# One decoder layer: self-attention, top-54 cross-attention and gated feed-forward network

A Trainium2 kernel in Tile, and a series of changes to it. Each change is traced through the code, then its result is given.

The kernel runs one decoder layer over two batches: self-attention with scaled weight codes, cross-attention whose softmax keeps the 54 largest scores of each row, and a gated feed-forward network with layer normalisation. Most large matrix products go through `seven`, which forms a 2 by 2 block product from seven TensorE products, two PSUM tags `r` and `z`, and operand sums that `combine_a`, `combine_b`, `sums_a` and `sums_b` prepare on VectorE or GpSimd. Nearly all of the SBUF in use belongs to pool `sb`, in which every tag has one slot as large as its largest tile, so a new tile on a tag waits until the previous tile has had its last access. Generators such as `clips`, `combine_mem` and `turn_weights` are stepped inside the loops of `up`, so that batch 1's cross-attention is prepared while batch 0's feed-forward runs. Tracked accesses to tiles generate all semaphores.

## The inputs

The reference program's inputs, by name, type and shape:

~~~text
x: float32 [2, 512, 512]
ctx_2048: float32 [2, 1024, 512]
L0_attn_wq_codes: float32 [512, 2048]
L0_attn_wq_scales: float32 [16, 2048]
L0_attn_bq: float32 [2048]
L0_attn_wk_codes: float32 [512, 2048]
L0_attn_wk_scales: float32 [16, 2048]
L0_attn_bk: float32 [2048]
L0_attn_wv_codes: float32 [512, 2048]
L0_attn_wv_scales: float32 [16, 2048]
L0_attn_bv: float32 [2048]
L0_attn_wo_codes: float32 [2048, 512]
L0_attn_wo_scales: float32 [64, 512]
L0_attn_bo: float32 [512]
L0_xattn_W_qkv: float32 [1536, 512]
L0_xattn_W_o: float32 [512, 512]
L0_xattn_beta_q: float32 []
L0_xattn_beta_k: float32 []
L0_xattn_gate: float32 []
L0_xattn_log_tau: float32 []
L0_ffn_w_gate_up: float32 [4096, 512]
L0_ffn_w_down: float32 [512, 2048]
~~~

## The kernel

This version passes the check below.

~~~python
import math
from contextlib import ExitStack
from itertools import chain
import concourse.bass as bass
import concourse.tile as tile
from concourse import mybir
from concourse.masks import make_identity
from concourse._compat import with_exitstack
F32 = mybir.dt.float32
AF = mybir.ActivationFunctionType
ALU = mybir.AluOpType
AX = mybir.AxisListType
PSUM = bass.MemoryType.PSUM
P = 128
EPS = 1e-5
CLIP_K = 54
LOWEST = -3.4e38
@with_exitstack
def decoder_layer(
    ctx: ExitStack,
    tc: tile.TileContext,
    x: bass.AP,
    xT: bass.AP,
    mem: bass.AP,
    memT: bass.AP,
    wqk: bass.AP,
    wqk_s: bass.AP,
    bqkv: bass.AP,
    wv: bass.AP,
    wv_s: bass.AP,
    wo: bass.AP,
    wo_s: bass.AP,
    bo: bass.AP,
    xwq: bass.AP,
    xwo: bass.AP,
    wgu: bass.AP,
    wdn: bass.AP,
    out: bass.AP,
):
    nc = tc.nc
    B, S, D = x.shape
    M = mem.shape[1]
    H = wqk.shape[0]
    KD = D // P
    NT = S // P
    NK = M // P
    NI = wgu.shape[0]
    BLK = 32
    NB = P // BLK
    GH = 4
    GW = GH * P
    NG = H // GH
    HK, HS, HD = KD // 2, S // 2, D // 2
    HSCALE = 1.0 / math.sqrt(P)
    const = ctx.enter_context(tc.tile_pool(name="const", bufs=1))
    small = ctx.enter_context(tc.tile_pool(name="small", bufs=6))
    sb = ctx.enter_context(tc.tile_pool(name="sb", bufs=1))
    ps = ctx.enter_context(tc.tile_pool(name="ps", bufs=2, space=PSUM))
    def bank(tag, name):
        return ps.tile([P, 512], F32, tag=tag, name=name)
    def double(name, shape=(2, 512)):
        return ps.tile([P, *shape], F32, tag="z", name=name)
    def place(tag, shape, name):
        return sb.tile([P, *shape], F32, tag=tag, name=name)
    ident = const.tile([P, P], F32, name="ident")
    make_identity(nc, ident)
    eps = const.tile([P, 1], F32, name="eps")
    nc.vector.memset(eps, EPS)
    bqkv_sb = const.tile([P, 3 * H + 4], F32, name="bqkv_sb")
    bq_sb, bk_sb, bv_sb = (bqkv_sb[:, n * H : (n + 1) * H] for n in range(3))
    cs = bqkv_sb[:, 3 * H :]
    coef = const.tile([P, 1], F32, name="coef")
    ALEFT = lambda a, c: {1: a[0], 2: a[1], 3: c[3], 4: a[3], 5: c[0], 6: c[1], 7: c[2]}
    BRIGHT = lambda b, c: {1: b[0], 2: b[2], 3: b[3], 4: c[3], 5: c[0], 6: c[1], 7: c[2]}
    def combine_a(eng, a, c):
        a00, a01, a10, a11 = a
        c = [c[:, n] for n in range(4)]
        eng.tensor_tensor(c[0], a10, a11, ALU.add)
        eng.tensor_tensor(c[1], c[0], a00, ALU.subtract)
        eng.tensor_tensor(c[2], a00, a10, ALU.subtract)
        eng.tensor_tensor(c[3], a01, c[1], ALU.subtract)
        return ALEFT(a, c)
    def combine_b(eng, b, c):
        b00, b01, b10, b11 = b
        c = [c[:, n] for n in range(4)]
        eng.tensor_tensor(c[0], b01, b00, ALU.subtract)
        eng.tensor_tensor(c[1], b11, c[0], ALU.subtract)
        eng.tensor_tensor(c[2], b11, b01, ALU.subtract)
        eng.tensor_tensor(c[3], b10, c[1], ALU.subtract)
        return BRIGHT(b, c)
    def blocks(w):
        k, n = w.shape[1] // 2, w.shape[2] // 2
        return w[:, :k, :n], w[:, :k, n:], w[:, k:, :n], w[:, k:, n:]
    def blocks_t(w):
        a00, a10, a01, a11 = blocks(w)
        return a00, a01, a10, a11
    def blocks_pair(w):
        k = w.shape[1] // 2
        return w[:, :k, 0, :], w[:, k:, 0, :], w[:, :k, 1, :], w[:, k:, 1, :]
    def sums_a(eng, a, c, steps):
        for n, w in enumerate(steps):
            a00, a01, a10, a11 = (f[:, w] for f in a)
            eng.tensor_tensor(c[0][n], a10, a11, ALU.add)
            eng.tensor_tensor(c[1][n], c[0][n], a00, ALU.subtract)
            yield
            eng.tensor_tensor(a10, a00, a10, ALU.subtract)
            eng.tensor_tensor(c[2][n], a01, c[1][n], ALU.subtract)
            yield
    def sums_b(eng, b, c):
        b00, b01, b10, b11 = b
        eng.tensor_tensor(c[0], b01, b00, ALU.subtract)
        eng.tensor_tensor(c[1], b11, c[0], ALU.subtract)
        eng.tensor_tensor(b01, b11, b01, ALU.subtract)
        eng.tensor_tensor(c[2], b10, c[1], ALU.subtract)
        return BRIGHT(b, (c[0], c[1], b01, c[2]))
    def chunks(f):
        return f if isinstance(f, list) else [f[:, k, :] for k in range(f.shape[1])]
    open_product = []
    seven_count = [0]
    def close():
        if open_product:
            open_product.pop()()
    def seven(name, stat, mov, cols, on_second, on_first, bias=(0.0, 0.0), late=False):
        n = seven_count[0] % 2
        seven_count[0] += 1
        r = bank("r", f"r{name}")[:, :HS]
        z = double(f"z{name}", (4, HS))
        u = place(f"u{n}", (3, HS), f"u{name}")
        def product(i, o, start=True):
            left, right = chunks(stat[i]), chunks(mov[i])
            for k in range(len(left)):
                nc.tensor.matmul(
                    o,
                    left[k][:, cols],
                    right[k],
                    start=start and k == 0,
                    stop=k == len(left) - 1,
                    skip_group_check=not start,
                )
        def keep(i, at):
            nc.scalar.activation(u[:, i, :], r, AF.Identity, bias=at)
        if late:
            product(2, z[:, 1, :])
        product(1, r)
        keep(0, bias[0])
        if not late:
            product(2, z[:, 1, :])
        product(5, z[:, 2, :])
        product(6, r, False)
        keep(1, bias[0])
        close()
        product(7, r, False)
        keep(2, bias[1])
        product(4, z[:, 0, :])
        on_second(z[:, 0::2, :], u[:, 2:3, :].to_broadcast([P, 2, HS]))
        def rest():
            product(3, z[:, 2, :], False)
            on_first(z[:, 1:3, :], u[:, 0:2, :])
        open_product.append(rest)
    res, rb, xts, xcs = {}, {}, {}, {}
    def load_xT(b):
        xt = place(f"xT{b}", (KD, S), f"x0T{b}")
        for n in range(2):
            nc.sync.dma_start(
                out=xt[:, n * HK : (n + 1) * HK, :],
                in_=xT[b, n * HD : (n + 1) * HD, :].rearrange("(k p) s -> p k s", p=P),
            )
        xts[b] = xt
    def combine_x(eng, b, name):
        xcs[b] = combine_b(eng, blocks(xts[b]), place(f"xc{b}", (4, HK, HS), f"{name}c{b}"))
    def load_residual():
        bo_sb = place("mt", (D,), "bo_sb")
        nc.sync.dma_start(out=bo_sb, in_=bo.to_broadcast([P, D]))
        for b in range(B):
            rb[b] = place(f"res{b}", (NT, D), f"res{b}")
            nc.sync.dma_start(out=rb[b], in_=x[b].rearrange("(t p) d -> p t d", p=P))
            for t in range(NT):
                res[b, t] = rb[b][:, t, :]
                nc.gpsimd.tensor_tensor(res[b, t], res[b, t], bo_sb, ALU.add)
    def load_const():
        nc.sync.dma_start(out=bqkv_sb, in_=bqkv)
    def coefficient():
        alpha = const.tile([P, 1], F32, name="alpha")
        nc.scalar.activation(alpha, cs[:, 2:3], AF.Exp, scale=-1.0)
        tau = const.tile([P, 1], F32, name="tau")
        nc.scalar.activation(tau, cs[:, 3:4], AF.Exp)
        beta = const.tile([P, 1], F32, name="beta")
        nc.vector.tensor_scalar_add(alpha, alpha, 1.0)
        nc.vector.reciprocal(alpha, alpha)
        nc.vector.tensor_mul(coef, alpha, cs[:, 0:1])
        nc.vector.tensor_scalar(beta, alpha, -1.0, 1.0, ALU.mult, ALU.add)
        nc.vector.tensor_mul(beta, beta, cs[:, 1:2])
        nc.vector.tensor_add(coef, coef, beta)
        nc.vector.tensor_scalar_mul(coef, coef, D**-0.5)
        nc.vector.tensor_mul(coef, coef, tau)
    def transpose_tokens(b, name):
        xt = place(f"xT{b}", (KD, S), f"{name}{b}")
        pts2 = [double(f"{name}ps{b}_{n}") for n in range(HK)]
        pt = [pts2[k // 2][:, k % 2, :] for k in range(KD)]
        for t in range(NT):
            for k in range(KD):
                nc.tensor.transpose(
                    pt[k][:, t * P : (t + 1) * P], res[b, t][:, k * P : (k + 1) * P], ident
                )
        for k in range(KD):
            if k % 2:
                nc.scalar.copy(xt[:, k, :], pt[k])
            else:
                nc.vector.tensor_copy(xt[:, k, :], pt[k])
        xts[b] = xt
    def turn(tiles, kc, tmps, dests, order=None):
        tg = NT // len(tmps)
        for g, tmp in zip(order or range(len(tmps)), tmps):
            for n in range(tg):
                nc.vector.transpose(
                    tmp[:, :, :, n, :].rearrange("p n k c -> p k n c"),
                    tiles[g * tg + n].rearrange("p (k n a) -> p k n a", n=NB, a=BLK),
                )
            for i in range(NB):
                for n in range(NB):
                    nc.sync.dma_start(
                        out=dests[i][n * BLK : (n + 1) * BLK, g, :, :],
                        in_=tmp[i * BLK : (i + 1) * BLK, n, :, :, :].rearrange("a k t c -> a k (t c)"),
                    )
            yield
    def turn_x(b, tmp, tag, name):
        xt = place(tag, (NB, KD, P), f"{name}{b}")
        for _ in turn(
            [res[b, t] for t in range(NT)],
            KD,
            [place(tmp, (NB, KD, NT, BLK), f"{name}t{b}")],
            [xt[:, i : i + 1, :, :] for i in range(NB)],
        ):
            pass
        xts[b] = xt
    def combine_turned(eng, b, tag, name):
        x4 = [
            xts[b][:, 2 * h : 2 * h + 2, k * HK : (k + 1) * HK, :].rearrange("p i k c -> p k i c")
            for k in range(2)
            for h in range(2)
        ]
        xcs[b] = combine_b(eng, x4, place(tag, (4, HK, 2, P), f"{name}c{b}"))
    def in_order(a):
        return a.rearrange("p (t i c) -> p i t c", t=NT, i=NB)
    def turned(a):
        return a.rearrange("p (i t c) -> p i t c", t=NT, i=NB)
    def layernorm(b, name):
        mv = small.tile([P, NT, 2], F32, tag="mv", name=f"mv{name}{b}")
        for t in range(NT):
            st = small.tile([P, 6], F32, tag="st", name=f"st{name}{b}_{t}")
            nc.vector.bn_stats(st, res[b, t])
            nc.vector.bn_aggr(mv[:, t, :], st)
        sd = small.tile([P, NT], F32, tag="sd", name=f"sd{name}{b}")
        nc.scalar.activation(sd, mv[:, :, 1], AF.Sqrt, bias=eps)
        nc.vector.reciprocal(sd, sd)
        nb = small.tile([P, NT], F32, tag="nb", name=f"nb{name}{b}")
        nc.vector.scalar_tensor_tensor(nb, mv[:, :, 0], -1.0, sd, ALU.mult, ALU.mult)
        for t in range(NT):
            r = res[b, t]
            nc.scalar.activation(
                r, r, AF.Identity, bias=nb[:, t : t + 1], scale=sd[:, t : t + 1]
            )
    half_m = M // 2
    mems, memTs, xw, qts, sts, ats = {}, {}, {}, {}, {}, {}
    def load_memT(b):
        if b == 0:
            mt = place("mt", (KD, M), "memT0")
            nc.sync.dma_start(out=mt, in_=memT[b].rearrange("(k p) m -> p k m", p=P))
            memTs[b] = [mt[:, :HK, :], mt[:, HK:, :]]
        else:
            memTs[b] = []
            for n in range(2):
                mt = place(f"tq{n}", (HK, M), f"memT1_{n}")
                nc.sync.dma_start(
                    out=mt,
                    in_=memT[b, n * HD : (n + 1) * HD, :].rearrange("(k p) m -> p k m", p=P),
                )
                memTs[b].append(mt)
    def load_mem(b):
        if b == 0:
            mt = place("mt", (NK, D), "mem0")
            nc.sync.dma_start(out=mt, in_=mem[b].rearrange("(k p) f -> p k f", p=P))
            mems[b] = [mt[:, : NK // 2, :], mt[:, NK // 2 :, :]]
        else:
            mems[b] = []
            for n in range(2):
                mt = place(f"pt{n}", (NK // 2, D), f"mem1_{n}")
                nc.sync.dma_start(
                    out=mt,
                    in_=mem[b, n * half_m : (n + 1) * half_m, :].rearrange("(k p) f -> p k f", p=P),
                )
                mems[b].append(mt)
    def load_xw(name, w, tag, b=0):
        xw[name] = place(tag, (KD, D), f"{name}{b}")
        nc.sync.dma_start(out=xw[name], in_=w.rearrange("(k p) f -> p k f", p=P))
    def xquery(b, is_turned=True):
        qt = place(f"xc{b}", (KD, S), f"qt{b}")
        for m in range(KD):
            pq = bank("r", f"xq{b}_{m}")
            for k in range(KD):
                nc.tensor.matmul(
                    pq,
                    xw["wq"][:, k, m * P : (m + 1) * P],
                    xts[b][:, :, k, :] if is_turned else xts[b][:, k, :],
                    start=(k == 0),
                    stop=(k == KD - 1),
                )
            if is_turned:
                nc.scalar.copy(in_order(qt[:, m, :]), turned(pq))
            else:
                nc.scalar.copy(qt[:, m, :], pq)
        qts[b] = qt
    def put(dst, z, u, is_turned=True):
        if not is_turned:
            nc.vector.tensor_add(dst.rearrange("p (h s) -> p h s", h=2), z, u)
            return
        o = in_order(dst)
        for h in range(2):
            nc.vector.tensor_add(
                o[:, 2 * h : 2 * h + 2],
                *(f[:, h, :].rearrange("p (i t c) -> p i t c", t=NT, i=NB // 2) for f in (z, u)),
            )
    def seven_xquery(b, w_tag, q_tag, c_tags):
        w = xw["wq"]
        for k in range(KD):
            nc.scalar.activation(w[:, k, :], w[:, k, :], AF.Copy, scale=coef)
        wc = combine_a(nc.gpsimd, blocks_t(w), place(w_tag, (4, HK, HD), f"wqc{b}"))
        qt = place(q_tag, (KD, S), f"qt{b}")
        q4 = blocks_t(qt)
        c12 = place(c_tags[0], (2, HK, HS), f"qc{b}_12")
        c4 = place(c_tags[1], (HK, HS), f"qc{b}_4")
        for m in range(HK):
            def second(z, u, m=m):
                put(qt[:, HK + m, :], z, u)
            def first(z, u, m=m):
                put(qt[:, m, :], z, u)
                c = [c12[:, 0, m : m + 1]], [c12[:, 1, m : m + 1]], [c4[:, m : m + 1]]
                for _ in sums_a(nc.vector, q4, c, [slice(m, m + 1)]):
                    pass
            seven(f"xq{b}_{m}", wc, xcs[b], slice(m * P, (m + 1) * P), second, first)
        close()
        qts[b] = ALEFT(q4, (c12[:, 0], c12[:, 1], q4[2], c4))
    def combine_memT(b, tags):
        mts = []
        t4 = place(tags[2], (2, HK, HS), f"mT{b}_4")
        for n in range(2):
            g = slice(n * S, (n + 1) * S)
            b4 = [f[:, :, g][:, :, h] for f in memTs[b] for h in (slice(0, HS), slice(HS, S))]
            t12 = place(tags[n], (2, HK, HS), f"mT{b}_{n}")
            mts.append(sums_b(nc.gpsimd, b4, (t12[:, 0], t12[:, 1], t4[:, n])))
        memTs[b] = mts
    def seven_xscores(b):
        for s in range(NT // 2):
            for n in range(2):
                def add(z, u, s=s, n=n, h=1):
                    o = sts[b, 2 * h + s][:, n * S : (n + 1) * S]
                    put(o, z, u, False)
                seven(
                    f"xs{b}_{s}_{n}",
                    qts[b],
                    memTs[b][n],
                    slice(s * P, (s + 1) * P),
                    add,
                    lambda z, u, add=add: add(z, u, h=0),
                    late=s == 0 and n == 0,
                )
        close()
    def score_tiles(b, tags):
        t = 0
        for tag, n in tags:
            sti = place(tag, (n, M), f"s{b}_{t}")
            for k in range(n):
                sts[b, t] = sti[:, k, :]
                t += 1
    def xscores(b, t):
        s = sts[b, t]
        sc = double(f"xs{b}_{t}", (M,))
        for half in range(2):
            cols = slice(half * half_m, (half + 1) * half_m)
            for k in range(KD):
                nc.tensor.matmul(
                    sc[:, cols],
                    qts[b][:, k, t * P : (t + 1) * P],
                    memTs[b][k // HK][:, k % HK, cols],
                    start=(k == 0),
                    stop=(k == KD - 1),
                )
            nc.scalar.activation(s[:, cols], sc[:, cols], AF.Copy, scale=coef)
    def clip(b, t, tag):
        s = sts[b, t]
        top = small.tile([P, 8], F32, tag="top", name=f"top{b}_{t}")
        nc.vector.max(top, s)
        mx = small.tile([P, 1], F32, tag="mx", name=f"mx{b}_{t}")
        nc.vector.tensor_scalar_mul(mx, top[:, 0:1], -1.0)
        work = place(tag, (M,), f"work{b}_{t}")
        src = s
        for r in range((CLIP_K - 1) // 8):
            nc.vector.match_replace(work, top, src, LOWEST)
            src = work
            top = small.tile([P, 8], F32, tag="top", name=f"top{b}_{t}_{r}")
            nc.vector.max(top, work)
            yield
        at = (CLIP_K - 1) % 8
        e = work
        nc.scalar.activation(e, s, AF.Exp, bias=mx)
        sm = small.tile([P, 1], F32, tag="xsm", name=f"xsm{b}_{t}")
        nc.vector.scalar_tensor_tensor(
            s, s, top[:, at : at + 1], e, ALU.is_ge, ALU.mult, accum_out=sm
        )
        nc.vector.reciprocal(sm, sm)
        nc.scalar.activation(s, s, AF.Copy, scale=sm)
        yield
    def clips(b, tags):
        for n, t in enumerate(range(NT) if b == 0 else (0, 2, 1, 3)):
            yield from clip(b, t, tags[n % len(tags)])
    def turn_weights(b, tmps, tags):
        tg = NT // len(tmps)
        at = [
            place(tag, (NB // 2 * len(tmps), NK, tg * BLK), f"at{b}_{n}")
            for n, tag in enumerate(tags)
        ]
        ats[b] = [
            a[:, :, k : k + NK // 2, :].rearrange("p i k c -> p k i c")
            for k in (0, NK // 2)
            for a in at
        ]
        dests = [at[i // 2][:, i % 2 * len(tmps) : (i % 2 + 1) * len(tmps), :, :] for i in range(NB)]
        shaped = (place(tag, (NB, NK, tg, BLK), f"att{b}_{n}") for n, tag in enumerate(tmps))
        yield from turn([sts[b, t] for t in range(NT)], NK, list(shaped), dests, (0, 2, 1, 3))
    def transpose_weights(b, tags):
        at = []
        for k in range(NK):
            if k % (NK // 2) == 0:
                ath = place(tags[k // (NK // 2)], (NK // 2, S), f"at{b}_{k}")
                at.append(ath)
            if k % 2 == 0:
                trs = double(f"atr{b}_{k}")
            tr = trs[:, k % 2, :]
            for t in range(NT):
                nc.tensor.transpose(
                    tr[:, t * P : (t + 1) * P], sts[b, t][:, k * P : (k + 1) * P], ident
                )
            nc.scalar.copy(ath[:, k % (NK // 2), :], tr)
        ats[b] = [a[:, :, h] for a in at for h in (slice(0, HS), slice(HS, S))]
    def combine_mem(b, tags):
        hk = NK // 2
        a4 = [f[:, :, h] for f in mems[b] for h in (slice(0, HD), slice(HD, D))]
        a4 = a4[0], a4[2], a4[1], a4[3]
        c1, c2 = (place(tags[n], (hk, HD), f"mc{b}_{n}") for n in range(2))
        c4 = [place(tag, (hk // 2, HD), f"mc{b}_{tag}") for tag in tags[2:]] if len(tags) > 3 else None
        if c4 is None:
            t = place(tags[2], (hk, HD), f"mc{b}_2")
            c4 = [t[:, : hk // 2], t[:, hk // 2 :]]
        steps = [slice(k, k + 2) for k in range(0, hk, 2)]
        mems[b] = ALEFT(a4, (c1, c2, a4[2], [c[:, k] for c in c4 for k in range(hk // 2)]))
        yield from sums_a(
            nc.gpsimd, a4, ([c1[:, w] for w in steps], [c2[:, w] for w in steps], c4), steps
        )
    def combine_at(b, tags):
        shape = (NK // 2, HS) if b == 0 else (NK // 2, NT * 2, BLK)
        c = [place(tag, shape, f"atc{b}_{n}") for n, tag in enumerate(tags)]
        ats[b] = sums_b(nc.vector, ats[b], c)
    def xattend(b, ot_tags):
        oth = [place(tag, (2, S), f"xo{b}_{n}") for n, tag in enumerate(ot_tags)]
        ot = [t[:, n, :] for t in oth for n in range(2)]
        for m in range(HK):
            seven(
                f"xav{b}_{m}",
                mems[b],
                ats[b],
                slice(m * P, (m + 1) * P),
                lambda z, u, m=m: put(ot[HK + m], z, u, b == 1),
                lambda z, u, m=m: put(ot[m], z, u, b == 1),
            )
            yield
        close()
        for t in range(NT):
            po = bank("r", f"xpo{b}_{t}")
            for k in (0, 2, 3, 1):
                nc.tensor.matmul(
                    po,
                    ot[k][:, t * P : (t + 1) * P],
                    xw["wo"][:, k, :],
                    start=(k == 0),
                    stop=(k == 1),
                )
            nc.vector.tensor_add(res[b, t], po, res[b, t])
    phases = [(0, 0), (0, 1)] + [(g, b) for b in range(B) for g in range(1, NG)]
    units = [(g, b, j) for g, b in phases for j in range(GH)]
    half_way = (NG + 1) * GH
    last = len(phases) - 1
    def owner(p):
        return 0 if p == 1 else p
    def place_of_qk(u):
        return (u if u < GH else (u - GH) % 5) if u < half_way else (1, 2, 0)[(u - half_way) % 3]
    qkw, vw, ow, ks, qs, pts, vs, ots, raw = {}, {}, {}, {}, {}, {}, {}, {}, {}
    parts = {}
    scale_count = [0]
    def load(key, tag, shape, source, scales):
        w = place(tag, shape, "w" + key)
        nc.sync.dma_start(out=w, in_=source)
        raw[key] = (w, scales)
    def load_scales(key, n, queue):
        w, scales = raw[key]
        at, sv = scales[n]
        part = w if at is None else w[:, at, :]
        sct = place(f"sc{scale_count[0] % 3}", tuple(part.shape[1:]), f"s{key}_{n}")
        scale_count[0] += 1
        queue.dma_start(out=sct, in_=sv)
        parts[key, n] = (part, sct)
    def dequantise(eng, key, n=0):
        part, sct = parts.pop((key, n))
        k = part.shape[1] // 2
        for w in (slice(0, k), slice(k, None)) if eng is nc.gpsimd else (slice(None),):
            eng.tensor_tensor(part[:, w], part[:, w], sct[:, w], ALU.mult)
    def load_qk(u):
        g, b, j = units[u]
        h = g * GH + j
        load(f"qk{u}", f"wqk{place_of_qk(u)}", (KD, 2, P), wqk[h], [(None, wqk_s[h])])
    def load_v(p):
        g, b = phases[p]
        load(
            f"v{p}",
            "wv",
            (KD, GW),
            wv[:, g * GW : (g + 1) * GW].rearrange("(k p) f -> p k f", p=P),
            [(slice(n * HK, (n + 1) * HK), wv_s[g, n]) for n in range(2)],
        )
    def load_o(p):
        g, b = phases[p]
        load(
            f"o{p}",
            "v0" if p == last else "wo",
            (GH, D),
            wo[g * GW : (g + 1) * GW, :].rearrange("(k p) f -> p k f", p=P),
            [(slice(n * 2, (n + 1) * 2), wo_s[g, n]) for n in range(2)],
        )
    def combine_qk(eng, u):
        w = raw[f"qk{owner(u // GH) * GH + u % GH}"][0]
        qkw[u] = combine_a(eng, blocks_pair(w), place(f"wc{u % 2}", (4, HK, P), f"wc{u}"))
    def combine_v(eng, p):
        w = raw[f"v{owner(p)}"][0]
        vw[p] = combine_a(eng, blocks_t(w), place("cmb0", (4, HK, GW // 2), f"vc{p}"))
    def values(p):
        g, b = phases[p]
        wc = vw.pop(p)
        vt = place(f"v{p % 2}", (NT, GW), f"v{p}")
        vr = vt.rearrange("p (h s) (c f) -> p h s c f", h=2, c=2)
        for s in range(NT // 2):
            def second(z, u, s=s):
                nc.vector.tensor_add(vr[:, :, s, 1, :], z, u)
            def first(z, u, s=s):
                nc.vector.tensor_add(vr[:, :, s, 0, :], z, u)
            seven(f"v{p}_{s}", xcs[b], wc, slice(s * P, (s + 1) * P), second, first)
        vs[p] = vt
    def queries_keys(u):
        g, b, j = units[u]
        h = g * GH + j
        qt = place(f"q{u % 2}", (2, HS), f"q{u}")
        kt = place(f"k{u % 2}", (2, HS), f"k{u}")
        seven(
            f"qk{u}",
            qkw[u],
            xcs[b],
            slice(0, P),
            lambda z, c: nc.vector.tensor_add(kt, z, c),
            lambda z, c: nc.vector.tensor_add(qt, z, c),
            (bq_sb[:, h : h + 1], bk_sb[:, h : h + 1]),
        )
        qs[u], ks[u] = qt.rearrange("p n s -> p (n s)"), kt.rearrange("p n s -> p (n s)")
    def weights(u):
        q, k = qs.pop(u), ks.pop(u)
        tq = place(f"tq{u % 2}", (NB, NT, NT, BLK), f"tq{u}")
        for t in range(NT):
            if t % 2 == 0:
                scs = double(f"sc{u}_{t}")
                nms = small.tile([P, 2], F32, tag="nm", name=f"nm{u}_{t}")
                for n in range(2):
                    nc.tensor.matmul(
                        scs[:, n, :],
                        q[:, (t + n) * P : (t + n + 1) * P],
                        k,
                        start=True,
                        stop=True,
                    )
                nc.vector.reduce_max(nms, scs, axis=AX.X, negate=True)
                nc.scalar.mul(nms, nms, HSCALE)
            pr = place(f"p{t}", (S,), f"p{u}_{t}")
            sm = small.tile([P, 1], F32, tag="sm", name=f"sm{u}_{t}")
            nc.scalar.activation(
                pr,
                scs[:, t % 2, :],
                AF.Exp,
                bias=nms[:, t % 2 : t % 2 + 1],
                scale=HSCALE,
                accum_out=sm,
            )
            nc.vector.reciprocal(sm, sm)
            nc.scalar.activation(pr, pr, AF.Copy, scale=sm)
            nc.vector.transpose(
                tq[:, :, :, t, :].rearrange("p n k c -> p k n c"),
                pr.rearrange("p (k n a) -> p k n a", n=NB, a=BLK),
            )
        pt = place(f"pt{u % 2}", (NB, NT, P), f"pt{u}")
        for n in range(NB):
            for i in range(NB):
                nc.sync.dma_start(
                    out=pt[n * BLK : (n + 1) * BLK, i, :, :],
                    in_=tq[i * BLK : (i + 1) * BLK, n, :, :, :].rearrange("a k t c -> a k (t c)"),
                )
        pts[u] = pt
    def attend(u):
        g, b, j = units[u]
        h = g * GH + j
        pt = pts.pop(u)
        av = bank("t", f"av{u}")
        for k in range(NT):
            nc.tensor.matmul(
                av,
                vs[u // GH][:, k, j * P : (j + 1) * P],
                pt[:, :, k, :],
                start=(k == 0),
                stop=(k == NT - 1),
            )
            if k == NT // 2 - 1:
                close()
        if j % 2 == 0:
            p = u // GH
            if p < last:
                ots[p, j // 2] = place(f"ot{j // 2}", (2, S), f"ot{u}")
            elif j == 0:
                pair = place("xc0", (2, 2, S), "ot_last")
                ots[p, 0], ots[p, 1] = pair[:, 0], pair[:, 1]
        nc.scalar.activation(
            in_order(ots[u // GH, j // 2][:, j % 2, :]),
            turned(av),
            AF.Identity,
            bias=bv_sb[:, h : h + 1],
        )
    def combine_o(eng, p):
        w = raw[f"o{p}"][0]
        ow[p] = combine_a(eng, blocks_t(w), place("wv" if p == last else "cmb1", (4, GH // 2, HD), f"oc{p}"))
    def project(p):
        g, b = phases[p]
        lo, hi = ots.pop((p, 0)), ots.pop((p, 1))
        oc = combine_b(
            nc.vector,
            (lo[:, :, :HS], lo[:, :, HS:], hi[:, :, :HS], hi[:, :, HS:]),
            place("cmb0", (4, GH // 2, HS), f"otc{p}"),
        )
        rr = rb[b].rearrange("p (h s) (c f) -> p h s c f", h=2, c=2)
        for s in range(NT // 2):
            def add(z, u, s=s, c=1):
                o = rr[:, :, s, c, :]
                if g == NG - 1:
                    nc.vector.tensor_add(o, o, u)
                nc.vector.tensor_add(o, z, o)
                if g < NG - 1:
                    nc.gpsimd.tensor_tensor(o, o, u, ALU.add)
            seven(
                f"o{p}_{s}",
                oc,
                ow[owner(p)],
                slice(s * P, (s + 1) * P),
                add,
                lambda z, u, add=add: add(z, u, c=0),
            )
        close()
    load_qk(0)
    load_scales("qk0", 0, nc.scalar)
    load_xT(0)
    load_const()
    load_qk(1)
    load_scales("qk1", 0, nc.sync)
    load_v(0)
    load_scales("v0", 0, nc.sync)
    dequantise(nc.vector, "qk0")
    combine_x(nc.vector, 0, "x0")
    combine_qk(nc.vector, 0)
    load_scales("v0", 1, nc.sync)
    coefficient()
    dequantise(nc.vector, "qk1")
    combine_qk(nc.gpsimd, 1)
    dequantise(nc.vector, "v0", 0)
    dequantise(nc.vector, "v0", 1)
    combine_v(nc.gpsimd, 0)
    queries_keys(0)
    queries_keys(1)
    weights(0)
    values(0)
    close()
    weights(1)
    load_qk(2)
    load_scales("qk2", 0, nc.sync)
    load_qk(3)
    load_scales("qk3", 0, nc.sync)
    load_xT(1)
    load_residual()
    dequantise(nc.gpsimd, "qk2")
    combine_qk(nc.gpsimd, 2)
    dequantise(nc.gpsimd, "qk3")
    load_o(0)
    load_scales("o0", 0, nc.sync)
    load_scales("o0", 1, nc.sync)
    dequantise(nc.gpsimd, "o0", 0)
    dequantise(nc.gpsimd, "o0", 1)
    combine_o(nc.gpsimd, 0)
    due = {}
    for p in range(2, len(phases)):
        for j in range(GH):
            due.setdefault(p * GH + j - 1, []).append((f"qk{p * GH + j}", 0))
        for n in range(2):
            due.setdefault(p * GH - 3 + n, []).append((f"v{p}", n))
            due.setdefault((p * GH + 3 if p < last else p * GH + 2) + n, []).append((f"o{p}", n))
    search0 = clips(0, ("work",))
    def step(n):
        for _ in range(n):
            next(search0, None)
    lag = 2
    for i in range(len(units)):
        g, b, j = units[i]
        u = i + lag
        if u < len(units):
            gu, bu, ju = units[u]
            if ju == 0:
                values(u // GH)
            queries_keys(u)
            for key, n in due.get(u, []):
                dequantise(nc.gpsimd, key, n)
                if key == f"qk{u + 1}":
                    combine_qk(nc.gpsimd, u + 1)
                    if ju == GH - 1:
                        combine_v(nc.gpsimd, (u + 1) // GH)
                if key[0] == "o" and n == 1:
                    combine_o(nc.gpsimd, int(key[1:]))
            if i == half_way + 1:
                transpose_tokens(0, "x1T")
                xquery(0, False)
            if u + 1 < 2 * GH:
                combine_qk(nc.gpsimd, u + 1)
                if u + 1 == GH:
                    combine_v(nc.gpsimd, 1)
        p = i // GH
        if j == 0 and 0 < p < last:
            project(p - 1)
            if p > 1:
                load_o(p)
        if i == len(units) - 2:
            project(last - 1)
            load_xw("wo", xwo, "wo")
        attend(i)
        if i > half_way + 1:
            step(1)
        if u < len(units):
            weights(u)
            if i == last * GH - 1:
                load_o(last)
            if 2 * GH <= u + 3 < len(units):
                load_qk(u + 3)
            if ju == 0 and 1 < u // GH + 1 < len(phases):
                load_v(u // GH + 1)
            for key, n in due.get(u + 1, []):
                load_scales(key, n, nc.sync)
        if i == 0:
            combine_x(nc.vector, 1, "x0")
        if i == 2 * GH:
            load_memT(0)
        if i == half_way:
            load_xw("wq", xwq, "cmb0")
            layernorm(0, "a")
        if i == half_way + 1:
            score_tiles(0, (("wqk3", 1), ("wqk4", 1), ("xT0", 2)))
        if half_way < i <= half_way + NT:
            xscores(0, i - half_way - 1)
        if i == half_way + NT + 1:
            load_mem(0)
        if i > half_way + 1:
            step(2)
        if i == len(units) - 2:
            for _ in search0:
                pass
            free_sc = [f"sc{(scale_count[0] + n) % 3}" for n in range(3)]
            for _ in combine_mem(0, ("wqk2", *free_sc[:2])):
                pass
            transpose_weights(0, ("xT1", "xc1"))
    load_memT(1)
    combine_at(0, (free_sc[2], "work", "ot0"))
    attended = xattend(0, ("wqk0", "wqk1"))
    next(attended)
    project(last)
    layernorm(1, "a")
    turn_x(1, "v0", "v1", "x1T")
    combine_turned(nc.vector, 1, "v0", "x1")
    load_xw("wq", xwq, "wv", 1)
    load_mem(1)
    for _ in attended:
        pass
    combine_memT(1, ("wqk3", "wqk4", "ot1"))
    NH = NI // 2
    NQ = NH // 2
    wdns = {}
    def load_wdn(b, half):
        t = place("mt", (NH, D), f"wdn{b}_{half}")
        rows = wdn[half * NH * P : (half + 1) * NH * P, :]
        nc.sync.dma_start(out=t, in_=rows.rearrange("(i p) f -> p i f", p=P))
        wdns[b, half] = t
    def combine_wdn(b, half):
        a00, a01, a10, a11 = blocks_t(wdns[b, half])
        c = []
        for n in range(2):
            tag = ("cmb", "tq")[b + half > 0]
            two = place(f"{tag}{n}", (2, NQ, HD), f"dc{b}_{half}_{n}")
            c += [two[:, 0], two[:, 1]]
        wdns[b, half] = ALEFT((a00, a01, a10, a11), c)
        for k in range(0, NQ, 2):
            w = slice(k, k + 2)
            nc.gpsimd.tensor_tensor(c[0][:, w], a10[:, w], a11[:, w], ALU.add)
            nc.gpsimd.tensor_tensor(c[1][:, w], c[0][:, w], a00[:, w], ALU.subtract)
            yield
            nc.gpsimd.tensor_tensor(c[2][:, w], a00[:, w], a10[:, w], ALU.subtract)
            nc.gpsimd.tensor_tensor(c[3][:, w], a01[:, w], c[1][:, w], ALU.subtract)
            yield
    def up(b, half, eng, search=iter(()), between=iter(())):
        hs, c = [], []
        for tag, n in (("wv", NQ), ("wqk3", NQ // 2), ("wqk4", NQ // 2)):
            t = place(tag, (n, S), f"h{b}_{half}_{len(hs)}")
            hs += [t[:, i, :] for i in range(n)]
        for tag in (("xT1", "xc1"), ("cmb0", "cmb1"))[b]:
            two = place(tag, (2, NQ, HS), f"hc{b}_{half}_{len(c)}")
            c += [two[:, 0], two[:, 1]]
        lo, hi = hs[:NQ], hs[NQ:]
        parts4 = [[h[:, cols] for h in hh] for hh in (lo, hi) for cols in (slice(0, HS), slice(HS, S))]
        b00, b01, b10, b11 = parts4
        sums = []
        def combine_h(n):
            k = n % NQ
            if n < NQ:
                eng.tensor_tensor(c[0][:, k], b01[k], b00[k], ALU.subtract)
            else:
                eng.tensor_tensor(c[1][:, k], b11[k], c[0][:, k], ALU.subtract)
                eng.tensor_tensor(c[2][:, k], b11[k], b01[k], ALU.subtract)
                eng.tensor_tensor(c[3][:, k], b10[k], c[1][:, k], ALU.subtract)
        for n in range(NH):
            i = half * NH + n
            wt = place(("sc0", "sc1", "wqk1", "wqk2")[n % (3 + b)], (KD, 2, P), f"wgu{i}_{b}")
            nc.sync.dma_start(out=wt, in_=wgu[i])
            wc = combine_a(
                nc.gpsimd,
                blocks_pair(wt),
                place(("wc0", "wc1", "wqk0")[n % 3], (4, HK, P), f"wc{i}_{b}"),
            )
            ut = place(f"k{n % 2}", (2, HS), f"ut{i}_{b}")
            def second(z, u, ut=ut):
                nc.vector.tensor_add(ut, z, u)
                if sums:
                    sums.pop()()
            def first(z, u, i=i, n=n, ut=ut, ht=hs[n]):
                gt = place(f"q{n % 2}", (2, HS), f"gt{i}_{b}")
                nc.vector.tensor_add(gt, z, u)
                sg = place(f"p{n % 2}", (2, HS), f"sg{i}_{b}")
                nc.scalar.activation(sg, gt, AF.Silu)
                nc.vector.tensor_mul(
                    in_order(ht),
                    turned(ut.rearrange("p n s -> p (n s)")),
                    turned(sg.rearrange("p n s -> p (n s)")),
                )
                sums.append(lambda: combine_h(n))
            seven(f"gu{i}_{b}", wc, xcs[b], slice(0, P), second, first)
            for _ in range(2):
                next(search, None)
            if n > 1:
                next(between, None)
        close()
        sums.pop()()
        return BRIGHT(parts4, c)
    def down(b, half, hc, last_one=False):
        rr = rb[b].rearrange("p (h s) (c f) -> p h s c f", h=2, c=2)
        for s in range(NT // 2):
            def add(z, u, s=s, c=1):
                o = rr[:, :, s, c, :]
                if last_one:
                    nc.vector.tensor_add(o, o, u)
                    nc.vector.tensor_add(o, z, o)
                else:
                    nc.vector.tensor_add(o, z, o)
                    nc.gpsimd.tensor_tensor(o, o, u, ALU.add)
            seven(
                f"pd{b}_{half}_{s}",
                hc,
                wdns[b, half],
                slice(s * P, (s + 1) * P),
                add,
                lambda z, u, add=add: add(z, u, c=0),
            )
    def finish(b):
        for t in (2, 0, 3, 1):
            r = res[b, t]
            st = small.tile([P, 6], F32, tag="st", name=f"stc{b}_{t}")
            nc.vector.bn_stats(st, r)
            mv = small.tile([P, 2], F32, tag="mvc", name=f"mvc{b}_{t}")
            nc.vector.bn_aggr(mv, st)
            sd = small.tile([P, 1], F32, tag="sdc", name=f"sdc{b}_{t}")
            nc.scalar.activation(sd, mv[:, 1:2], AF.Sqrt, bias=eps)
            nc.vector.reciprocal(sd, sd)
            nc.vector.tensor_scalar(r, r, mv[:, 0:1], sd, ALU.subtract, ALU.mult)
            nc.sync.dma_start(out=out[b, t * P : (t + 1) * P, :], in_=r)
    load_wdn(0, 0)
    layernorm(0, "b")
    turn_x(0, "xc0", "xT0", "x2T")
    combine_turned(nc.vector, 0, "xc0", "x2")
    seven_xquery(1, "xT1", "xc1", ("sc1", "p3"))
    score_tiles(1, (("v0", 2), ("v1", 2)))
    seven_xscores(1)
    for _ in combine_wdn(0, 0):
        pass
    search1 = clips(1, ("work",))
    hc = up(0, 0, nc.vector, search1, combine_mem(1, ("wqk2", "sc2", "p2", "p3")))
    down(0, 0, hc)
    load_wdn(0, 1)
    search1 = chain(search1, turn_weights(1, ("ot0", "ot1", "ot0", "ot1"), ("cmb0", "cmb1")))
    hc = up(0, 1, nc.vector, search1, combine_wdn(0, 1))
    for _ in search1:
        pass
    combine_at(1, ("v0", "v1", "work"))
    for _ in xattend(1, ("ot0", "ot1")):
        pass
    layernorm(1, "b")
    turn_x(1, "v0", "v1", "x2T")
    combine_turned(nc.vector, 1, "v0", "x2")
    down(0, 1, hc)
    close()
    finish(0)
    load_wdn(1, 0)
    hc = up(1, 0, nc.vector, between=combine_wdn(1, 0))
    down(1, 0, hc)
    load_wdn(1, 1)
    hc = up(1, 1, nc.vector, between=combine_wdn(1, 1))
    down(1, 1, hc, True)
    close()
    finish(1)
def kernel(**inputs):
    import numpy as np
    import concourse.bacc as bacc
    from concourse.bass_utils import run_bass_kernel_spmd
    a = {n: np.asarray(v) for n, v in inputs.items()}
    D = a["x"].shape[-1]
    wgu = a["L0_ffn_w_gate_up"]
    NI = wgu.shape[0] // (2 * P)
    lay = {
        "x": a["x"],
        "xT": a["x"].transpose(0, 2, 1),
        "mem": a["ctx_2048"],
        "memT": a["ctx_2048"].transpose(0, 2, 1),
    }
    def rows(n):
        return np.repeat(a[n], 32, axis=0)
    qk = np.stack([a[f"L0_attn_w{n}_codes"] for n in "qk"], 1)
    qk_s = np.stack([rows(f"L0_attn_w{n}_scales") for n in "qk"], 1)
    lay["wqk"] = qk.reshape(D // P, P, 2, -1, P).transpose(3, 1, 0, 2, 4)
    lay["wqk_s"] = qk_s.reshape(D // P, P, 2, -1, P).transpose(3, 1, 0, 2, 4)
    scalars = ("beta_q", "beta_k", "gate", "log_tau")
    lay["bqkv"] = np.concatenate(
        [a[f"L0_attn_b{n}"].reshape(-1, P).T for n in "qkv"]
        + [np.tile(a[f"L0_xattn_{n}"].reshape(1, 1), (P, 1)) for n in scalars],
        1,
    )
    lay["bo"] = a["L0_attn_bo"].reshape(1, -1)
    for n in "vo":
        lay[f"w{n}"] = a[f"L0_attn_w{n}_codes"]
    v_s = rows("L0_attn_wv_scales").reshape(2, D // P // 2, P, -1, 4 * P)
    lay["wv_s"] = v_s.transpose(3, 0, 2, 1, 4)
    o_s = rows("L0_attn_wo_scales").reshape(-1, 2, 2, P, D)
    lay["wo_s"] = o_s.transpose(0, 1, 3, 2, 4)
    lay["xwq"] = a["L0_xattn_W_qkv"][:D].T
    lay["xwo"] = a["L0_xattn_W_o"].T
    lay["wgu"] = wgu.reshape(2, NI, P, D // P, P).transpose(1, 4, 3, 0, 2)
    lay["wdn"] = a["L0_ffn_w_down"].T
    nc = bacc.Bacc(
        "TRN2", target_bir_lowering=False, num_devices=1, dynamic_dma_scratch_size=1024
    )
    arrays, args = {}, []
    names = ["x", "xT", "mem", "memT", "wqk", "wqk_s", "bqkv", "wv", "wv_s", "wo", "wo_s", "bo"]
    names += ["xwq", "xwo", "wgu", "wdn"]
    for n in names:
        v = lay[n]
        v = np.ascontiguousarray(v)
        arrays[f"in_{n}"] = v
        args.append(
            nc.dram_tensor(f"in_{n}", v.shape, mybir.dt.from_np(v.dtype), kind="ExternalInput").ap()
        )
    args.append(nc.dram_tensor("out_0", a["x"].shape, F32, kind="ExternalOutput").ap())
    with tile.TileContext(nc) as tc:
        decoder_layer(tc, *args)
    r = run_bass_kernel_spmd(nc, [arrays], core_ids=[0])
    return r.results[0]["out_0"]
~~~

## The check

Each version is built for the chip and then run in the instruction-level simulator with its race detector on. The run must end, and the outputs must be finite and agree with the reference within bounds. A version can fail by a data race (a PSUM bank conflict among them), a semaphore race, a deadlock, NaN or inf, wrong values, a read of memory that it has not written, or a refusal by the build. The simulator fills memory that was never written with NaN and refuses most reads of bytes that still belong to an earlier tile. Tile gives a tile its slot at its first write; tiles of one tag take their slots in the order in which the code first writes them, while other ready work may be reordered; a deadlock over slots is found when the kernel is built.

## Change 1, to the kernel above

This one passes the check and is taken as given; some later changes start from it.

~~~diff
--- before.py
+++ after.py
@@ -413,7 +413,7 @@
     def clips(b, tags):
         for n, t in enumerate(range(NT) if b == 0 else (0, 2, 1, 3)):
             yield from clip(b, t, tags[n % len(tags)])
-    def turn_weights(b, tmps, tags):
+    def turn_weights(b, tmps, tags, c_tags):
         tg = NT // len(tmps)
         at = [
             place(tag, (NB // 2 * len(tmps), NK, tg * BLK), f"at{b}_{n}")
@@ -917,7 +917,7 @@
     hc = up(0, 0, nc.vector, search1, combine_mem(1, ("wqk2", "sc2", "p2", "p3")))
     down(0, 0, hc)
     load_wdn(0, 1)
-    search1 = chain(search1, turn_weights(1, ("ot0", "ot1", "ot0", "ot1"), ("cmb0", "cmb1")))
+    search1 = chain(search1, turn_weights(1, ("ot0", "ot1", "ot0", "ot1"), ("cmb0", "cmb1"), ("v0", "work")))
     hc = up(0, 1, nc.vector, search1, combine_wdn(0, 1))
     for _ in search1:
         pass
~~~

## Change 2, on top of change 1

~~~diff
--- before.py
+++ after.py
@@ -208,9 +208,9 @@
             else:
                 nc.vector.tensor_copy(xt[:, k, :], pt[k])
         xts[b] = xt
-    def turn(tiles, kc, tmps, dests, order=None):
+    def turn(tiles, kc, tmps, dests):
         tg = NT // len(tmps)
-        for g, tmp in zip(order or range(len(tmps)), tmps):
+        for g, tmp in enumerate(tmps):
             for n in range(tg):
                 nc.vector.transpose(
                     tmp[:, :, :, n, :].rearrange("p n k c -> p k n c"),
@@ -426,7 +426,15 @@
         ]
         dests = [at[i // 2][:, i % 2 * len(tmps) : (i % 2 + 1) * len(tmps), :, :] for i in range(NB)]
         shaped = (place(tag, (NB, NK, tg, BLK), f"att{b}_{n}") for n, tag in enumerate(tmps))
-        yield from turn([sts[b, t] for t in range(NT)], NK, list(shaped), dests, (0, 2, 1, 3))
+        b4, c = ats[b], []
+        for t, _ in enumerate(turn([sts[b, t] for t in range(NT)], NK, list(shaped), dests)):
+            yield
+            if t == 1:
+                two = place(c_tags[0], (2, NK // 2, NT * 2, BLK), f"atc{b}")
+                c = [two[:, 0], two[:, 1], place(c_tags[1], (NK // 2, NT * 2, BLK), f"atc{b}_4")]
+            for g in (0, 1) if t == 1 else (t,) if t > 1 else ():
+                sums_b(nc.vector, *([f[:, :, g::NT, :] for f in fs] for fs in (b4, c)))
+        ats[b] = BRIGHT(b4, (c[0], c[1], b4[1], c[2]))
     def transpose_weights(b, tags):
         at = []
         for k in range(NK):
@@ -457,8 +465,7 @@
             nc.gpsimd, a4, ([c1[:, w] for w in steps], [c2[:, w] for w in steps], c4), steps
         )
     def combine_at(b, tags):
-        shape = (NK // 2, HS) if b == 0 else (NK // 2, NT * 2, BLK)
-        c = [place(tag, shape, f"atc{b}_{n}") for n, tag in enumerate(tags)]
+        c = [place(tag, (NK // 2, HS), f"atc{b}_{n}") for n, tag in enumerate(tags)]
         ats[b] = sums_b(nc.vector, ats[b], c)
     def xattend(b, ot_tags):
         oth = [place(tag, (2, S), f"xo{b}_{n}") for n, tag in enumerate(ot_tags)]
@@ -917,11 +924,10 @@
     hc = up(0, 0, nc.vector, search1, combine_mem(1, ("wqk2", "sc2", "p2", "p3")))
     down(0, 0, hc)
     load_wdn(0, 1)
-    search1 = chain(search1, turn_weights(1, ("ot0", "ot1", "ot0", "ot1"), ("cmb0", "cmb1"), ("v0", "work")))
+    search1 = chain(search1, turn_weights(1, ("ot0", "ot1", "ot0", "ot1"), ("cmb0", "cmb1"), ("sc2", "work", "wqk2")))
     hc = up(0, 1, nc.vector, search1, combine_wdn(0, 1))
     for _ in search1:
         pass
-    combine_at(1, ("v0", "v1", "work"))
     for _ in xattend(1, ("ot0", "ot1")):
         pass
     layernorm(1, "b")
~~~

The change turns batch 1's weight tiles in plain order and forms their sums inside `turn_weights`, on `sc2` and `work`, in place of `combine_at(1, ...)`. Two things are to be checked: whether each slice `g::NT` given to `sums_b` holds only blocks already turned, and whether the earlier tiles on `sc2` and `work` have their last reads before `sums_b` first writes the `atc1` tiles.

With four temporaries `tg` is 1, and step `g` of `turn` fills indices `g` and `g + 4` of both `at` tiles, which is `g::NT`. Slices 0 and 1 are summed at `t == 1`, and 2 and 3 at their own step, so each is already turned.

On `work`, the last `clip` ends its reads in `scalar_tensor_tensor`. On `sc2`, `c2` of `combine_mem(1, ...)` is left operand 6 of `xattend(1, ...)`, whose right operand 6 is computed from the sum written to `sc2`. With one slot that is a circular wait, but it belongs to scheduling, on leaving `TileContext`. Pool `sb` is laid out earlier, inside `decoder_layer`.

There `(2, NK // 2, NT * 2, BLK)` is 2·4·8·32 floats, 8 KiB, on `sc2`, a 4 KiB tag before. The starting version's tags take 16·8 + 16 + 13·4 + 2·3 + 8·2 = 218 KiB. Four more leave 2,048 B of the partition's 224 KiB (the Trainium skill, SBUF). `small` alone, eleven tags of six 32-byte slots, needs 2,112 B.

Verdict: the build refuses it.

Result: the version was refused by the build.

~~~text
ValueError: Not enough space for pool "sb" with 222 kb per partition, max_allocated=0 in MemoryType.SB. There was 219.90625 kb per partition left
  Pool allocated at kernel.py:57
  line 999, in kernel: decoder_layer(tc, *args)
~~~

## Change 3, to the kernel above

This one passes the check and is taken as given; a later change starts from it.

~~~diff
--- before.py
+++ after.py
@@ -457,8 +457,7 @@
             nc.gpsimd, a4, ([c1[:, w] for w in steps], [c2[:, w] for w in steps], c4), steps
         )
     def combine_at(b, tags):
-        shape = (NK // 2, HS) if b == 0 else (NK // 2, NT * 2, BLK)
-        c = [place(tag, shape, f"atc{b}_{n}") for n, tag in enumerate(tags)]
+        c = [place(tag, (NK // 2, HS), f"atc{b}_{n}") for n, tag in enumerate(tags)]
         ats[b] = sums_b(nc.vector, ats[b], c)
     def xattend(b, ot_tags):
         oth = [place(tag, (2, S), f"xo{b}_{n}") for n, tag in enumerate(ot_tags)]
~~~

## Change 4, on top of change 1

~~~diff
--- before.py
+++ after.py
@@ -208,9 +208,9 @@
             else:
                 nc.vector.tensor_copy(xt[:, k, :], pt[k])
         xts[b] = xt
-    def turn(tiles, kc, tmps, dests, order=None):
+    def turn(tiles, kc, tmps, dests):
         tg = NT // len(tmps)
-        for g, tmp in zip(order or range(len(tmps)), tmps):
+        for g, tmp in enumerate(tmps):
             for n in range(tg):
                 nc.vector.transpose(
                     tmp[:, :, :, n, :].rearrange("p n k c -> p k n c"),
@@ -426,7 +426,15 @@
         ]
         dests = [at[i // 2][:, i % 2 * len(tmps) : (i % 2 + 1) * len(tmps), :, :] for i in range(NB)]
         shaped = (place(tag, (NB, NK, tg, BLK), f"att{b}_{n}") for n, tag in enumerate(tmps))
-        yield from turn([sts[b, t] for t in range(NT)], NK, list(shaped), dests, (0, 2, 1, 3))
+        b4, c = ats[b], []
+        for t, _ in enumerate(turn([sts[b, t] for t in range(NT)], NK, list(shaped), dests)):
+            yield
+            if t == 1:
+                two = place(c_tags[0], (2, NK // 2, NT * 2, BLK), f"atc{b}")
+                c = [two[:, 0], two[:, 1], place(c_tags[1], (NK // 2, NT * 2, BLK), f"atc{b}_4")]
+            for g in (0, 1) if t == 1 else (t,) if t > 1 else ():
+                sums_b(nc.vector, *([f[:, :, g::NT, :] for f in fs] for fs in (b4, c)))
+        ats[b] = BRIGHT(b4, (c[0], c[1], b4[1], c[2]))
     def transpose_weights(b, tags):
         at = []
         for k in range(NK):
@@ -457,8 +465,7 @@
             nc.gpsimd, a4, ([c1[:, w] for w in steps], [c2[:, w] for w in steps], c4), steps
         )
     def combine_at(b, tags):
-        shape = (NK // 2, HS) if b == 0 else (NK // 2, NT * 2, BLK)
-        c = [place(tag, shape, f"atc{b}_{n}") for n, tag in enumerate(tags)]
+        c = [place(tag, (NK // 2, HS), f"atc{b}_{n}") for n, tag in enumerate(tags)]
         ats[b] = sums_b(nc.vector, ats[b], c)
     def xattend(b, ot_tags):
         oth = [place(tag, (2, S), f"xo{b}_{n}") for n, tag in enumerate(ot_tags)]
@@ -921,7 +928,6 @@
     hc = up(0, 1, nc.vector, search1, combine_wdn(0, 1))
     for _ in search1:
         pass
-    combine_at(1, ("v0", "v1", "work"))
     for _ in xattend(1, ("ot0", "ot1")):
         pass
     layernorm(1, "b")
~~~

The change turns batch 1's weight tiles in plain order and forms their sums inside `turn_weights`, on `v0` and `work`, in place of `combine_at(1, ...)`. Two things are to be checked: whether the score tile on `v0` has its last read before `sums_b` first writes `atc1` there, and whether the slices `g::NT` together cover each block of `ats[1]` once, after its turn.

`score_tiles(1, (("v0", 2), ("v1", 2)))` puts `sts[1, 0]` and `sts[1, 1]` in one tile on `v0`. After the clips, its only readers are the `nc.vector.transpose` calls of `turn` at `g` 0 and 1. The tile on `c_tags[0]` is placed at `t == 1`, after both calls, and neither transpose needs a sum. So the slot comes free before `sums_b` first writes it. The new tile has 2·4·8·32 floats, 8 KiB, the size of `(NT, GW)`, so `v0` does not grow. `work` was last read by the final `scalar_tensor_tensor` of `clips`, and its new tile has 4 KiB, like `(M,)`.

`tg` is 1, and step `g` sends its blocks to `dests[i][..., g, :, :]`, which are indices `g` and `g + 4` of both `at` tiles. The slices are {0, 4} and {1, 5} at `t == 1`, {2, 6} at 2 and {3, 7} at 3. All eight indices are taken once, after their turn, so the in-place `b01` is subtracted once. The operand sums are complete, in the `(i t c)` order that `put` unpacks.

Verdict: it passes the check.

Result: the version passed the check.

## Change 5, on top of change 3

~~~diff
--- before.py
+++ after.py
@@ -413,7 +413,7 @@
     def clips(b, tags):
         for n, t in enumerate(range(NT) if b == 0 else (0, 2, 1, 3)):
             yield from clip(b, t, tags[n % len(tags)])
-    def turn_weights(b, tmps, tags):
+    def turn_weights(b, tmps, tags, c_tags):
         tg = NT // len(tmps)
         at = [
             place(tag, (NB // 2 * len(tmps), NK, tg * BLK), f"at{b}_{n}")
@@ -426,7 +426,18 @@
         ]
         dests = [at[i // 2][:, i % 2 * len(tmps) : (i % 2 + 1) * len(tmps), :, :] for i in range(NB)]
         shaped = (place(tag, (NB, NK, tg, BLK), f"att{b}_{n}") for n, tag in enumerate(tmps))
-        yield from turn([sts[b, t] for t in range(NT)], NK, list(shaped), dests, (0, 2, 1, 3))
+        order = (0, 2, 1, 3)
+        b4, c, before = ats[b], None, None
+        for t, _ in zip(order, turn([sts[b, t] for t in range(NT)], NK, list(shaped), dests, order)):
+            if before is None:
+                c = [place(tag, (NK // 2, NT * 2, BLK), f"atc{b}_{n}") for n, tag in enumerate(c_tags)]
+            else:
+                yield
+                sums_b(nc.vector, *([f[:, :, before::NT, :] for f in fs] for fs in (b4, c)))
+            before = t
+            yield
+        sums_b(nc.vector, *([f[:, :, before::NT, :] for f in fs] for fs in (b4, c)))
+        ats[b] = BRIGHT(b4, (c[0], c[1], b4[1], c[2]))
     def transpose_weights(b, tags):
         at = []
         for k in range(NK):
@@ -916,11 +927,10 @@
     hc = up(0, 0, nc.vector, search1, combine_mem(1, ("wqk2", "sc2", "p2", "p3")))
     down(0, 0, hc)
     load_wdn(0, 1)
-    search1 = chain(search1, turn_weights(1, ("ot0", "ot1", "ot0", "ot1"), ("cmb0", "cmb1")))
+    search1 = chain(search1, turn_weights(1, ("ot0", "ot1", "ot0", "ot1"), ("cmb0", "cmb1"), ("sc2", "work", "wqk2")))
     hc = up(0, 1, nc.vector, search1, combine_wdn(0, 1))
     for _ in search1:
         pass
-    combine_at(1, ("v0", "v1", "work"))
     for _ in xattend(1, ("ot0", "ot1")):
         pass
     layernorm(1, "b")
~~~

The change forms batch 1's weight sums inside `turn_weights`, one turned tile behind the order `(0, 2, 1, 3)`, on `sc2`, `work` and `wqk2`, and drops `combine_at(1, ...)`. Two things are to be checked: whether the earlier tiles on those three tags have their last reads before the `atc1` tiles are first written, and whether `before` selects each turned slice exactly once.

`combine_mem(1, ("wqk2", "sc2", "p2", "p3"))` places `c1` on `wqk2` and `c2` on `sc2`, and `ALEFT` makes them left operands 5 and 6 of `mems[1]`. Their last readers are `product(5, ...)` and `product(6, r, False)` in the two passes of `xattend(1, ...)`, behind the loop that drains `search1`. Only `work` is finished, by the last clip's `scalar_tensor_tensor`.

Each tag of `sb` has one slot. The first instruction of `sums_b` writes `c[0]` on `sc2`, so it waits for `c2` to be released. That needs `product(6, r, False)`, whose right operand by `BRIGHT` is `c[1]`, formed as `b11` minus `c[0]`. So `c[0]` waits for a product that waits for `c[0]`: no slot is free, and the circle is closed. On `wqk2`, `c[2]` would wait for `product(5, ...)`, whose right operand is `c[0]`, but `c[2]` is formed from `c[1]` and so after `c[0]`, and `sc2` stops first.

`before` runs 0, 2, 1 inside the loop and 3 after it. Each slice of two indices is selected once, after its turn, which leaves the slot wait as it is. The build deadlocks.

Verdict: it deadlocks.

Result: the version deadlocked.

~~~text
DeadlockException: Deadlock detected!
Tile atc1_0_5608 (needed by I-5665, InstTensorTensor from kernel.py::111) is waiting for a slot of tag 'sc2' of pool 'sb' (bufs=1); all of that tag's slots are held by mc1_1_4960.
Tile wdn1_0_5988 (needed by I-5989, InstDMACopy from kernel.py::815) is waiting for a slot of tag 'mt' of pool 'sb' (bufs=1); all of that tag's slots are held by wdn0_1_5276.
Tile wgu6_1_6209 (needed by I-6210, InstDMACopy from kernel.py::856) is waiting for a slot of tag 'wqk1' of pool 'sb' (bufs=1); all of that tag's slots are held by wgu2_1_6057.
Tile wgu4_1_6133 (needed by I-6134, InstDMACopy from kernel.py::856) is waiting for a slot of tag 'sc0' of pool 'sb' (bufs=1); all of that tag's slots are held by wgu0_1_5995.
[cut]
~~~
